# A change to a kernel

A Trainium2 kernel in raw Bass. Each change is traced through the code before it is run; then its result is given, and at the end why.

## The inputs

The reference program's inputs, by name, type and shape:

~~~text
L0_attn_x: float32 [8, 512, 128]
L0_attn_W_rvk: float32 [384, 128]
L0_attn_W_out: float32 [128, 128]
L0_attn_time_decay: float32 [128]
L0_attn_time_first: float32 [128]
L0_ffn_Win: float32 [128, 64]
L0_ffn_bin_: float32 [64]
L0_ffn_W1: float32 [64, 16]
L0_ffn_b1: float32 [64, 16]
L0_ffn_W2: float32 [64, 16]
L0_ffn_b2: float32 [64]
L0_ffn_Wout: float32 [64, 128]
L0_ffn_bout: float32 [128]
L0_c: float32 [8, 128]
L0_wmod: float32 [128, 768]
L1_attn_W_Q: float32 [128, 128]
L1_attn_W_K: float32 [128, 128]
L1_attn_W_V: float32 [128, 128]
L1_attn_W_O: float32 [128, 128]
L1_ffn_w_g: float32 [8, 128]
L1_ffn_c_fc: float32 [8, 128, 512]
L1_ffn_c_proj: float32 [8, 512, 128]
L1_c: float32 [8, 128]
L1_wmod: float32 [128, 768]
L2_attn_W_in: float32 [128, 128]
L2_attn_b_in: float32 [128]
L2_attn_W_qkva: float32 [2048, 128]
L2_attn_b_qkva: float32 [2048]
L2_attn_W_y: float32 [128, 512]
L2_attn_b_y: float32 [128]
L2_attn_W_out: float32 [128, 128]
L2_attn_b_out: float32 [128]
L2_attn_h0_re: float32 [8, 32, 32]
L2_attn_h0_im: float32 [8, 32, 32]
L2_ffn_gate_w: float32 [2, 128]
L2_ffn_w1: float32 [2, 128, 512]
L2_ffn_b1: float32 [2, 512]
L2_ffn_w2: float32 [2, 512, 128]
L2_ffn_b2: float32 [2, 128]
L2_ffn_sw1: float32 [128, 512]
L2_ffn_sb1: float32 [512]
L2_ffn_sw2: float32 [512, 128]
L2_ffn_sb2: float32 [128]
L2_c: float32 [8, 128]
L2_wmod: float32 [128, 768]
L3_attn_Wq: float32 [128, 1024]
L3_attn_Wk: float32 [128, 1024]
L3_attn_Wv: float32 [128, 256]
L3_attn_Wa: float32 [128, 8]
L3_attn_Wb: float32 [128, 8]
L3_attn_Wg: float32 [128, 256]
L3_attn_Wo: float32 [256, 128]
L3_attn_A_log: float32 [8]
L3_attn_dt_bias: float32 [8]
L3_attn_conv_q: float32 [1024, 4]
L3_attn_conv_k: float32 [1024, 4]
L3_attn_conv_v: float32 [256, 4]
L3_attn_o_norm_w: float32 [32]
L3_ffn_W_r: float32 [128, 128]
L3_ffn_W_k: float32 [128, 128]
L3_ffn_W_v: float32 [128, 128]
L3_ffn_mu_r: float32 [128]
L3_ffn_mu_k: float32 [128]
L3_c: float32 [8, 128]
L3_wmod: float32 [128, 768]
~~~

## The kernel

This version passes the check below. Parts that the changes do not touch are left out, as marked.

~~~python
from contextlib import ExitStack
import numpy as np
import concourse.bass as bass
from concourse import mybir
F32 = mybir.dt.float32
U32 = mybir.dt.uint32
ALU = mybir.AluOpType
ACT = mybir.ActivationFunctionType
AX = mybir.AxisListType
C = 128
B = 8
T = 512
# ... lines 13 to 15 left out
LEAST = -37.0
SA, CA, GA, SB_, CB, GB = range(6)
class Steps:
    def __init__(self, steps, stage, counts, unit=1):
        self.steps, self.stage, self.counts, self.unit, self.n = steps, stage, counts, unit, 0
    def did(self, name=None):
        self.n += self.unit
        if name is not None:
            self.counts[self.stage, self.steps.name, name] = self.n
        return self.unit
    def at(self, name):
        return self.counts.get((self.stage, self.steps.name, name), 1)
class Kernel:
    def __init__(self, nc, counts):
        self.nc, self.counts, self.stack, self.w = nc, counts, ExitStack(), {}
# ... lines 31 to 46 stand in the diff
        self.k, self.st, self.tag, self.x, self.h, self.tmp = k, st, tag, x, h, tmp
        self.pc, self.pv = k.ps[:, bank_c, :], k.ps[:, bank_v, :]
        self.shift, self.scale = mod[:, shift:shift + 1], mod[:, scale:scale + 1]
    def tensor(self, e):
        pe, act, dve, pool, _ = self.st
# ... lines 52 to 56 left out
        pe, act, dve, pool, _ = self.st
# ... lines 58 to 64 left out
    def vector(self, e):
        pe, act, dve, pool, _ = self.st
        g = self.tag
        e.wait_ge(act.steps, act.at(g + "rs"))
        e.tensor_tensor(self.tmp[:, 1, :], self.pc, self.tmp[:, 2, :], ALU.mult).then_inc(dve.steps, dve.did())
        e.wait_ge(dve.steps, dve.n)
        e.tensor_scalar(self.h, self.tmp[:, 1, :], self.scale, self.shift, ALU.mult, ALU.add).then_inc(dve.steps, dve.did(g + "h"))
def ts(i, n):
    return slice(i * n, (i + 1) * n)
# ... lines 74 to 89 left out
    pe, act, dve, pool, dma = k.stage("load_" + group)
    with k.nc.Block() as block:
        @block.sync
        def _(e):
            for name in GROUPS[group]:
                e.dma_start(k.w[name][:], a[name]).then_inc(dma.steps, dma.did("all"))
            e.wait_ge(dma.steps, dma.at("all"))
# ... lines 97 to 100 left out
    k.X = k.sb("X", [C, B, T])
    k.eps = k.sb("eps", [C, 1])
    k.mod = k.sb("mod", [C, 4, 6, B])
    k.modb = k.sb("modb", [C, 4, 6])
    st = pe, act, dve, pool, dma = k.stage("load")
# ... lines 106 to 110 left out
        def _(e):
            for name, ap in a.items():
                if name in GROUPS["all"] + GROUPS["modulation"]:
                    e.dma_start(k.w[name][:], ap).then_inc(dma.steps, dma.did())
            e.dma_start(k.X[:], a["x"]).then_inc(dma.steps, dma.did("all"))
            e.wait_ge(dma.steps, dma.at("all"))
        @block.scalar
        def _(e):
            e.wait_ge(dma.steps, dma.at("all"))
            e.activation(cT[:], k.w["cT"][:], ACT.Exp, scale=-1.0).then_inc(act.steps, act.did("exp"))
# ... lines 121 to 148 left out
        def _(e):
            e.wait_ge(dve.steps, dve.at("silu"))
            for l in range(4):
                for s in range(6):
                    i = (l * 6 + s) * B
                    ins = e.matmul(k.ps[:, 0, i:i + B], k.w["wmod"][:, l, ts(s, C)], cT[:, l, :], start=True, stop=True)
            ins.then_inc(pe.steps, pe.did("mod"))
# ... lines 156 to 162 left out
    pe, act, dve, pool, dma = k.stage("wkv_prologue")
    with nc.Block() as block:
        @block.scalar
        def _(e):
            e.activation(k.w_decay[:], k.w["decay"][:], ACT.Exp).then_inc(act.steps, act.did("exp"))
        @block.tensor
        def _(e):
            e.matmul(k.ps[:, 0, 0:1], k.w["Wout0"][0:64, :], k.w["b2_0"][0:64, :], start=True, stop=True).then_inc(pe.steps, pe.did("const"))
# ... lines 171 to 186 left out
        xb, h, ks, er, e1, e2, f1, f2, pm, n1, d1, y = (lanes(name, [C, T]) for name in (
            "xb", "h", "k", "er", "e1", "e2", "f1", "f2", "pm", "n1", "d1", "y"))
        pp, aa, bb = (lanes(name, [C, T + 1]) for name in ("pp", "aa", "bb"))
        tmp, modb = lanes("tmp", [C, 3, T]), lanes("modb", [C, 4, 6])
        e2v, n2 = ([tmp[l][:, i, :] for l in range(2)] for i in range(2))
        hid = k.sb("l0_hid", [C, 8, T], stack=s)
        bank = lambda l, i: k.ps[:, 4 * l + i, :]
# ... lines 194 to 354 left out
def flat(ap):
    return ap.rearrange("p a t -> p (a t)")
# ... lines 357 to 361 left out
        pe, act, dve, pool, dma = k.stage("choose")
        with k.nc.Block() as block:
            @block.tensor
            def _(e):
                for b in range(B):
                    ins = e.matmul(k.ps[0:16, 0, 0:16], qbar[:, b, :], kbar[:, b, :], start=(b == 0), stop=(b == B - 1))
                ins.then_inc(pe.steps, pe.did("score"))
# ... lines 369 to 377 left out
            def _(e):
                e.wait_ge(dve.steps, dve.at("idx"))
                e.dma_start(idx_row[0:1, :].rearrange("a (t s) -> a t s", s=3), idx[:, 0:3]).then_inc(dma.steps, dma.did("row"))
                e.wait_ge(dma.steps, dma.at("row"))
        k.end()
def block_attention(k, q1, k1, v1, idx_row):
    nc = k.nc
    NK, BLOCKS = 96, 4
# ... lines 386 to 396 left out
        scored = k.ps[:, 0:4, 0:4 * NK].rearrange("p g (n k) -> p g n k", k=NK)
# ... lines 398 to 535 left out
        ob, xb, h, tmp, modb = lanes("ob", [C, T]), lanes("xb", [C, T]), lanes("h", [C, T]), lanes("tmp", [C, 3, T]), lanes("modb", [C, 4, 6])
        bank = lambda l, i: k.ps[:, 2 * l + i, :]
# ... lines 538 to 557 left out
                def _(e):
                    for l in range(LANES):
                        e.tensor_copy(ob[l][:], flat(o1[:, batch(l), :])).then_inc(pool.steps, pool.did(f"ob{l}"))
                    for l in range(LANES):
                        e.wait_ge(dve.steps, dve.at(f"n{l}h"))
                        e.tensor_copy(flat(h1[:, batch(l), :]), h[l][:]).then_inc(pool.steps, pool.did())
                @block.scalar
                def _(e):
                    e.preload_act_table_set(EXP_LN)
                    for l in range(LANES):
                        n[l].scalar(e)
                        e.activation(flat(k.X[:, batch(l), :]), xb[l][:], ACT.Copy).then_inc(act.steps, act.did())
# ... lines 570 to 584 left out
def route(k, lg, gate_rows):
    E, NT = 8, B * T // C
    CAP = int(1.25 * B * T * 2 / E)
    nc = k.nc
    with ExitStack() as s:
# ... lines 590 to 600 left out
        rows = k.sb("rt_rows", [C, 2, C], stack=s)
        wide = lambda ap: ap.unsqueeze(2).to_broadcast([C, NT, E])
        pe, act, dve, pool, dma = k.stage("route")
        with nc.Block() as block:
# ... lines 605 to 644 left out
                e.tensor_copy(rows[:].rearrange("p a t -> p (a t)"), k.ps[:, 2, 0:2 * C]).then_inc(dve.steps, dve.did("rows"))
# ... lines 646 to 667 left out
            def _(e):
                e.wait_ge(dve.steps, dve.at("rows"))
                for i in range(2):
# ... lines 671 to 680 stand in the diff
        r = k.sb("ex_r", [C, 2, F, T], stack=s)
        hidden = lambda f: k.ps[:, f, :]
        total = lambda b: k.ps[:, 4 + b % 2, :]
        pe, act, dve, pool, dma = k.stage("experts")
# ... lines 685 to 696 stand in the diff
                    b, x = n // E, n % E
                    if x == 0:
                        e.wait_ge(dma.steps, dma.at(f"root{b}"))
# ... lines 700 to 703 left out
                for n in range(N):
                    if n + 1 < N:
                        scaled(n + 1)
                    for f in range(2):
# ... lines 708 to 715 stand in the diff
            def _(e):
                for n in range(N):
# ... lines 718 to 726 left out
            def _(e):
# ... lines 728 to 733 left out
                def down(n):
# ... lines 735 to 737 left out
                    for f in range(F):
                        if f < 2:
                            e.wait_ge(dve.steps, dve.at(f"r{n}{f}"))
                        else:
# ... lines 742 to 780 stand in the diff
        u, xb, h, rs = (sb(name, [C, T]) for name in ("u", "xb", "h", "rs"))
# ... lines 782 to 788 stand in the diff
        unit = sb("unit_qh", [C, 3, T])
# ... lines 790 to 795 left out
        F = [sb("F0", [C, T]), sb("F1", [C, T // 2]), sb("F2", [C, T // 2])]
        E = [sb("E0", [C, T]), sb("E1", [C, T // 2]), sb("E2", [C, T // 2])]
        F3, E3 = sb("F3", [C, 2, T]), sb("E3_lg", [C, 2, T])
        V = sb("V", [C, 4, 8, 96])
        KT = sb("KT", [C, 2, 4, C])
# ... lines 801 to 803 left out
        P = [k.ps[:, i, :] for i in range(8)]
# ... lines 805 to 809 left out
        def later(ap, n):
            return (ap, ap.rearrange("p r (c x) -> p r c x", c=2)[:, :, :, 8:16], ap[:, :, 16:32])[n]
# ... lines 812 to 816 left out
        def half_of(ap, i, later_half):
            if i == 0:
# ... lines 819 to 840 stand in the diff
                        if what == "center":
                            e.tensor_copy(xb[:], flat(k.X[:, bass.ds(mb, 1), :])).then_inc(pool.steps, pool.did("xb"))
# ... lines 843 to 863 left out
                def _(e):
                    def keys(_):
                        for r in range(2):
                            for i in range(4):
# ... lines 868 to 877 stand in the diff
                                e.wait_ge(pe.steps, pe.n)
                            for part, j, n_ in ((part, j, n_) for part in range(2) for j in range(4) for n_ in range(3)):
                                h4 = (turn_ + n_ // 2) % 4
# ... lines 881 to 894 stand in the diff
                            if j:
                                ins.then_inc(pe.steps, pe.did())
# ... lines 897 to 903 stand in the diff
                    def outputs(i):
# ... lines 905 to 910 left out
                        for turn_ in range(4):
                            for part, second, bank in ((part, second, bank) for part in range(2) for second in range(2) for bank in range(2)):
                                j, h4 = (turn_ + bank) % 4, 2 * bank + second
                                rows, t = ts(j, 32), slice(i * C + 32 * j, i * C + 32 * j + 32)
# ... lines 915 to 919 left out
                        for j, part, h4 in ((j, part, h4) for j in range(4) for part in range(2) for h4 in (0, 2, 1, 3)):
                            t = slice(i * C + 32 * j, i * C + 32 * j + 32)
                            ins = e.matmul(P[4 + h4 // 2][ts(h4 % 2, 64), t], H(4 * i + j, sg)[ts(h4, 32), (slice(32, 96), slice(0, 64))[part]],
                                           qs(sg)[ts(h4, 32), part, t], start=False, stop=(part == 1),
                                           tile_position=(32 * h4, 64 * (h4 % 2)), skip_group_check=True)
# ... lines 925 to 931 stand in the diff
                                         start=True, stop=True).then_inc(pe.steps, pe.did(f"v{x // 2}"))
# ... lines 933 to 955 stand in the diff
                                    e.wait_ge(act.steps, act.at("normed"))
                                e.matmul(P[6 + x % 2], k.w["W_qka"][:, j, ri, mg, :], u[:], start=True, stop=True).then_inc(pe.steps, pe.did(f"p{x}"))
                    def out(what):
# ... lines 959 to 966 left out
                            ins.then_inc(pe.steps, pe.did("yz"))
# ... lines 968 to 974 stand in the diff
                        for pair in range(2):
                            e.activation(y[:, copy_g, pair], P[4 + pair], ACT.Copy).then_inc(act.steps, act.did(f"copy{pair}"))
                    def keys(_):
# ... lines 978 to 985 left out
                    def make(what):
# ... lines 987 to 989 left out
                        elif what == "spread":
# ... lines 991 to 993 left out
                            e.activation(tmp[:, 2, :], tmp[:, 1, :], ACT.Exp, scale=-0.5).then_inc(act.steps, act.did("normed"))
                        elif what == "gate":
                            a = tmp[:, 0, :]
# ... lines 997 to 1004 stand in the diff
                                    if mg == 0 and ri == 0:
                                        e.wait_ge(dve.steps, dve.at("u"))
                                    e.activation((mag, spare)[ri], P[6 + x % 2], ACT.Square, bias=bias).then_inc(act.steps, act.did(f"square{ri}"))
# ... lines 1008 to 1041 left out
                    def out(what):
                        if what == "gate":
                            e.wait_ge(dve.steps, dve.at("yz"))
                            inverse_of_one_plus_exp(gate2[:])
                            e.activation(gate2[:], gate2[:], ACT.Exp, scale=-1.0).then_inc(act.steps, act.did("yz"))
# ... lines 1047 to 1054 stand in the diff
                        e.wait_ge(pe.steps, pe.at(f"s{i}"))
                        if i >= 2:
                            e.wait_ge(pe.steps, pe.at(f"y{i - 2}"))
                        whole = lambda ap: ap.rearrange("p (a x) -> p a x", a=8)
# ... lines 1059 to 1079 stand in the diff
                        if what == "center":
                            e.tensor_copy(k.modb[:], k.mod[:, :, :, bass.ds(mb, 1)].rearrange("p l s a -> p l (s a)")).then_inc(dve.steps, dve.did("modb"))
# ... lines 1082 to 1085 left out
                            e.tensor_scalar(h[:], tmp[:, 1, :], m[:, CA:CA + 1], m[:, SA:SA + 1], ALU.mult, ALU.add).then_inc(dve.steps, dve.did("normed"))
# ... lines 1087 to 1091 left out
                        elif what == "gated":
                            e.wait_ge(act.steps, act.at("z"))
                            e.tensor_tensor(u[:], u[:], tmp[:, 0, :], ALU.mult).then_inc(dve.steps, dve.did("u"))
# ... lines 1095 to 1100 stand in the diff
                        if what == "decays":
                            for plane in (R, I):
                                e.tensor_tensor(unit[:, plane], raw[:, tg, 2, plane - 1], rs[:], ALU.mult).then_inc(dve.steps, dve.did("unit"))
# ... lines 1104 to 1190 left out
                    def out(what):
# ... lines 1192 to 1198 left out
                        elif what == "gated":
                            e.wait_ge(act.steps, act.at("yz"))
                            e.tensor_tensor(h2[:], h2[:], gate2[:], ALU.mult).then_inc(dve.steps, dve.did("gated"))
                        elif what == "last":
# ... lines 1203 to 1210 stand in the diff
            def _(e):
# ... lines 1212 to 1214 left out
                    e.memset(t[:], 0.0).then_inc(dve.steps, dve.did())
# ... lines 1216 to 1231 stand in the diff
        lanes = lambda name, shape: [k.sb(f"m_{name}{l}", shape, stack=s) for l in range(2)]
        xb, h, tmp, masked, modb = (lanes(name, shape) for name, shape in
# ... lines 1234 to 1236 left out
        gate = k.sb("m_gate", [C, C], stack=s)
        bias = k.sb("m_bias", [C, 1], stack=s)
        P = [k.ps[:, i, :] for i in range(8)]
        pe, act, dve, pool, dma = k.stage("mlp2_start")
        with nc.Block() as block:
            @block.vector
            def _(e):
                e.tensor_tensor(dw[:], k.w["gate_w2"][:, 1:2], k.w["gate_w2"][:, 0:1], ALU.subtract).then_inc(dve.steps, dve.did())
                e.tensor_reduce(bias[:], k.w["b2_2"][:], AX.X, ALU.add).then_inc(dve.steps, dve.did())
                e.wait_ge(dve.steps, dve.n)
                e.tensor_copy(gate[:], dw[:, 0:1].to_broadcast([C, C])).then_inc(dve.steps, dve.did())
# ... lines 1248 to 1258 left out
                def _(e):
                    for l in range(2):
                        e.tensor_copy(xb[l][:], flat(k.X[:, batch(l), :])).then_inc(pool.steps, pool.did(f"xb{l}"))
                @block.tensor
                def _(e):
                    def down(i):
                        l, p_, f = order[i]
                        e.wait_ge(act.steps, act.at(f"r{i}"))
                        e.matmul(total(l), k.w["w2_2"][:, p_, f, :], r[:, i % 4, :], start=(i % 12 == 0), stop=(i % 12 == 11)).then_inc(pe.steps, pe.did(f"d{i}"))
# ... lines 1268 to 1312 left out
def delta_rule(k):
    nc = k.nc
    TAPS, NH, NT = 4, 8, 4
    with ExitStack() as s:
# ... lines 1317 to 1319 left out
        xb = k.sb("d_xb", [C, T], stack=s)
        hp = k.sb("d_hp", [C, T + 3], stack=s)
        QK = k.sb("d_QK", [C, 2, NH, T], stack=s)
        KT = k.sb("d_KT", [C, NT, NH, C], stack=s)
        VG = k.sb("d_values_gates", [C, 2, NT, 256], stack=s)
        V, G = VG[:, 0], VG[:, 1]
# ... lines 1326 to 1331 left out
        D = k.sb("d_D", [C, 2, 4, C], stack=s)
# ... lines 1333 to 1335 left out
        F, X, W = (k.sb("d_" + n, [C, 2, 4, 32], stack=s) for n in ("F", "X", "W"))
        rv, zz, ze, o1 = (k.sb("d_" + n, [C, 2, 4, 32], stack=s) for n in ("r", "zz", "ze", "o1"))
        P = [k.ps[:, i, :] for i in range(8)]
        m = k.modb[:, 3, :]
        pe, act, dve, pool, dma = k.stage("delta_start")
        with nc.Block() as block:
            @block.scalar
            def _(e):
                e.activation(neg_a[:], k.w["A_log"][:], ACT.Exp).then_inc(act.steps, act.did("a"))
            @block.vector
            def _(e):
                e.memset(hp[:, 0:3], 0.0).then_inc(dve.steps, dve.did())
                for j in range(TAPS):
                    e.tensor_tensor(w_v[:, j], k.w["Wv3"][:], k.w["conv_v"][:, j], ALU.mult).then_inc(dve.steps, dve.did())
                e.wait_ge(act.steps, act.at("a"))
                e.tensor_scalar(neg_a[:], neg_a[:], -1.0, None, ALU.mult).then_inc(dve.steps, dve.did())
# ... lines 1352 to 1357 left out
                def _(e):
                    src = k.dram["conv_qk"][n].rearrange("(a j) f -> a j f", a=1)
                    e.dma_start(taps, src.to_broadcast([C, TAPS, 8 * C])).then_inc(dma.steps, dma.did("taps"))
                @block.vector
                def _(e):
                    e.wait_ge(dma.steps, dma.at("taps"))
                    for j in range(TAPS):
                        e.tensor_tensor(w_qk[:, j, n], k.w["Wqk3"][:, n], taps[:, j], ALU.mult).then_inc(dve.steps, dve.did())
# ... lines 1366 to 1667 left out
                                e.tensor_tensor(ze[:, u], zz[:, u], wide("end", i, u, 32), ALU.mult).then_inc(dve.steps, dve.did(f"z{n}"))
# ... lines 1669 to 1701 left out
                            e.tensor_tensor(four("end"), four("gtot"), four("gc"), ALU.subtract).then_inc(dve.steps, dve.did("p_gc"))
# ... lines 1703 to 1743 left out
                def _(e):
                    e.wait_ge(pe.steps, pe.at("oT1"))
                    e.activation(OT[:, 1], P[1], ACT.Copy).then_inc(act.steps, act.did("oT"))
# ... lines 1747 to 1766 left out
def channel_mix(k):
    nc = k.nc
    with ExitStack() as s:
        lanes = lambda name, shape: [k.sb(f"c_{name}{l}", shape, stack=s) for l in range(2)]
        xb, dl, xr, xk, kk, rr = (lanes(n, [C, T]) for n in ("xb", "dl", "xr", "xk", "kk", "rr"))
        hp, tmp, modb = lanes("hp", [C, T + 1]), lanes("tmp", [C, 3, T]), lanes("modb", [C, 4, 6])
        bank = lambda l, i: k.ps[:, 4 * l + i, :]
        m = [modb[l][:, 3, :] for l in range(2)]
        with nc.Fori(0, B // 2) as pair:
# ... lines 1776 to 1780 left out
                def _(e):
                    for l in range(2):
                        e.tensor_copy(xb[l][:], flat(k.X[:, batch(l), :])).then_inc(pool.steps, pool.did(f"xb{l}"))
                    for l in range(2):
                        e.wait_ge(act.steps, act.at(f"k{l}"))
                        e.tensor_tensor(kk[l][:], kk[l][:], kk[l][:], ALU.mult).then_inc(pool.steps, pool.did(f"k2{l}"))
# ... lines 1787 to 1836 left out
            k.end()
def build(nc, a, counts, upto=99, first=0):
# ... lines 1839 to 1844 stand in the diff
                load(k, a, "layers01", s)
                wkv_mlp_prologue(k, s)
                q1 = k.sb("q1", [C, B, T], stack=s)
                k1 = k.sb("k1", [C, B, T], stack=s)
                v1 = k.sb("v1", [C, B, T], stack=s)
                qbar = k.sb("qbar", [C, B, 16], stack=s)
# ... lines 1851 to 1857 stand in the diff
                    block_attention(k, q1, k1, v1, idx_row)
# ... lines 1859 to 1869 stand in the diff
                routed_mlp(k)
# ... lines 1871 to 1878 left out
        pe, act, dve, pool, dma = k.stage("store")
        with nc.Block() as block:
            @block.sync
            def _(e):
                e.dma_start(a["out"], k.X[:]).then_inc(dma.steps, dma.did("out"))
                e.wait_ge(dma.steps, dma.at("out"))
# ... lines 1885 to 1933 left out
    s_, t_ = np.arange(C)[:, None] % 32, np.arange(32)[None]
# ... lines 1935 to 1942 left out
    rows = lambda v: c(np.broadcast_to(v[None], (C,) + v.shape))
# ... lines 1944 to 1952 left out
    s_, t_ = np.arange(C)[:, None], np.arange(C)[None]
# ... lines 1954 to 1964 left out
    counts, arrays = {}, layouts(inputs)
# ... lines 1966 to 1975 left out
~~~

## The check

Each version is built for the chip and then run in the instruction-level simulator with its race detector on. The run must end, and the outputs must be finite and agree with the reference within bounds. A version can fail by a data race, a semaphore race, a deadlock, NaN or inf, wrong values, a read of memory that it has not written, or a refusal by the build. The simulator fills memory that was never written with NaN and refuses most reads of bytes that still belong to an earlier tile.

## Change 1, to the kernel above

~~~diff
--- before.py
+++ after.py
@@ -31,16 +31,17 @@
         self.ps = self.stack.enter_context(nc.psum_tensor("ps", [128, 8, 512], F32))
         names = ("tensor_steps", "scalar_steps", "vector_steps", "gpsimd_steps", "dma_steps")
         self.sems = [self.stack.enter_context(nc.semaphore(n)) for n in names]
+        self.slots = [self.stack.enter_context(nc.semaphore(n)) for n in ("up_slot0", "up_slot1", "down_slot0", "down_slot1")]
     def sb(self, name, shape, dt=F32, stack=None):
         return (stack or self.stack).enter_context(self.nc.sbuf_tensor(name, shape, dt))
     def stage(self, name):
         pe, act, dve, pool, dma = (Steps(s, name, self.counts, u) for s, u in zip(self.sems, (1, 1, 1, 1, 16)))
         return pe, act, dve, pool, dma
-    def end(self):
+    def end(self, slots=()):
         with self.nc.Block() as block:
             @block.vector
             def _(v):
-                for s in self.sems:
+                for s in (*self.sems, *slots):
                     v.sem_clear(s)
 class Norm:
     def __init__(self, k, st, tag, bank_c, bank_v, x, h, mod, shift, scale, tmp):
@@ -671,10 +672,10 @@
                     e.dma_start(gate_rows[ts(i, 4), :].rearrange("x (n t) -> (x n) t", t=C), rows[:, i, :]).then_inc(dma.steps, dma.did("rows"))
                 e.wait_ge(dma.steps, dma.at("rows"))
         k.end()
-def experts(k, h1, gate_rows):
+def experts(k, h1, gate_rows, h_rows, batches):
     nc = k.nc
     E, F = 8, 4
-    N = B * E
+    N = batches * E
     with ExitStack() as s:
         root = k.sb("ex_root", [C, 2, E, T], stack=s)
         hs = k.sb("ex_hs", [C, 3, T], stack=s)
@@ -685,12 +686,14 @@
         with nc.Block() as block:
             @block.sync
             def _(e):
-                for b in range(B):
+                for b in range(batches):
                     if b >= 2:
                         e.wait_ge(dve.steps, dve.at(f"hs{8 * b - 9}"))
                     src = gate_rows[:, ts(b, T)].rearrange("(a x) t -> a x t", a=1)
                     e.dma_start(root[:, b % 2], src.to_broadcast([C, E, T])).then_inc(dma.steps, dma.did(f"root{b}"))
                     e.wait_ge(dma.steps, dma.at(f"root{b}"))
+                e.dma_start(h_rows, h1[:]).then_inc(dma.steps, dma.did("h"))
+                e.wait_ge(dma.steps, dma.at("h"))
             @block.vector
             def _(e):
                 def scaled(n):
@@ -708,8 +711,8 @@
                         e.wait_ge(act.steps, act.at(f"r{n}{f}"))
                         e.tensor_tensor(r[:, n % 2, f], r[:, n % 2, f], r[:, n % 2, f], ALU.mult).then_inc(dve.steps, dve.did(f"r{n}{f}"))
                     if n % E == 0 and n or n == N - 1:
-                        b = n // E - 1 if n < N - 1 else B - 1
-                        e.wait_ge(pe.steps, pe.at(f"y{b}"))
+                        b = n // E - 1 if n < N - 1 else batches - 1
+                        e.wait_ge(pe.steps, pe.at(f"d{E * b + E - 1}{F - 1}"))
                         xb = flat(k.X[:, b:b + 1, :])
                         e.scalar_tensor_tensor(xb, total(b), k.mod[:, 1, GB, b:b + 1], xb, ALU.mult, ALU.add).then_inc(dve.steps, dve.did(f"x{b}"))
             @block.scalar
@@ -742,39 +745,16 @@
                             e.wait_ge(act.steps, act.at(f"q{n}{f}"))
                         e.matmul(total(b), k.w["c_proj"][:, x, f, :], r[:, n % 2, f], start=(x == 0 and f == 0),
                                  stop=(x == E - 1 and f == F - 1)).then_inc(pe.steps, pe.did(f"d{n}{f}"))
-                        if x == E - 1 and f == F - 1:
-                            pe.counts[pe.stage, pe.steps.name, f"y{b}"] = pe.n
                 up(0)
                 for n in range(N):
                     if n + 1 < N:
                         up(n + 1)
                     down(n)
         k.end()
-class Silu:
-    def __init__(self, st, tag, psum, bias, out, tmp, ready):
-        self.st, self.tag, self.psum, self.bias, self.out, self.tmp, self.ready = st, tag, psum, bias, out, tmp, ready
-    def vector(self, e):
-        pe, act, dve, pool, _ = self.st
-        g, a = self.tag, self.tmp[:, 0, :]
-        e.wait_ge(pe.steps, pe.at(self.ready))
-        e.tensor_scalar(self.out, self.psum, self.bias, None, ALU.add).then_inc(dve.steps, dve.did())
-        e.wait_ge(dve.steps, dve.n)
-        e.tensor_scalar(a, self.out, LEAST, None, ALU.max).then_inc(dve.steps, dve.did(g + "z"))
-        e.wait_ge(act.steps, act.at(g + "i"))
-        e.tensor_tensor(self.out, self.out, a, ALU.mult).then_inc(dve.steps, dve.did(g + "o"))
-    def scalar(self, e):
-        pe, act, dve, pool, _ = self.st
-        g, a = self.tag, self.tmp[:, 0, :]
-        e.wait_ge(dve.steps, dve.at(g + "z"))
-        e.activation(a, a, ACT.Exp, scale=-1.0).then_inc(act.steps, act.did())
-        e.wait_ge(act.steps, act.n)
-        e.activation(a, a, ACT.Ln, bias=1.0).then_inc(act.steps, act.did())
-        e.wait_ge(act.steps, act.n)
-        e.activation(a, a, ACT.Exp, scale=-1.0).then_inc(act.steps, act.did(g + "i"))
 R, I = 1, 2
 KI, KR = 0, 1
 LOG_MIN = -19.0
-def gla(k):
+def gla(k, a, gate_rows, h_rows):
     nc = k.nc
     with ExitStack() as s:
         sb = lambda name, shape: k.sb("g_" + name, shape, stack=s)
@@ -782,7 +762,11 @@
         tmp = sb("tmp", [C, 3, T])
         mag, spare, ln1 = (tmp[:, i, :] for i in range(3))
         modo = sb("modo", [C, 4, 6])
-        h2, gate2, o2 = (sb(name, [C, T]) for name in ("h2", "gate2", "o2"))
+        h2, gate2, o2 = xb, h, xb
+        modx = sb("modx", [C, 4, 6])
+        hx = sb("hx", [C, T])
+        hs, fc, proj = sb("hs", [C, 2, T]), sb("fc", [C, 2, T]), sb("proj", [C, 2, 4, C])
+        r = sb("hidden", [C, 5, T])
         raw = sb("raw_qka", [C, 2, 3, 2, T])
         Q = [sb("Q0", [C, 3, T]), sb("Q1", [C, 3, T // 2]), sb("Q2", [C, 3, T // 2])]
         K = [sb(f"K{i}", [C, 2, T]) for i in range(3)]
@@ -819,22 +803,46 @@
                 return ap
             return blk(ap, 16 * i)[:, :, 8 * i:] if later_half else blk(ap, 16 * i)[:, :, :8 * i]
         packed = lambda ap, i: ap if i == 0 else blk(ap, 8 * i)
-        ORDER = (("copy", 0), ("keys", 0), ("scores", 0), ("turn", "decays"), ("turn", "values"), ("gains", 0), ("scores", 1), ("make", "center"),
-                 ("sums", 0), ("states", 0), ("gains", 1), ("make", "spread"), ("outputs", 0), ("turn", "run0"), ("make", "normed"), ("scores", 2),
-                 ("sums", 1), ("states", 1), ("make", "hidden"), ("gains", 2), ("outputs", 1), ("turn", "run1"), ("make", "gate"), ("sums", 2),
-                 ("states", 2), ("make", "gated"), ("turn", "blocks"), ("make", "project"), ("scores", 3), ("turn", "carry"), ("gains", 3),
-                 ("outputs", 2), ("make", "units"), ("turn", "turned"), ("sums", 3), ("states", 3), ("out", "hidden"), ("outputs", 3),
-                 ("out", "gate"), ("turn", "split"), ("out", "gated"), ("out", "last"))
+        ORDER = (("copy", 0), ("keys", 0), ("scores", 0), ("turn", "decays"), ("gains", 0), ("make", "center"), ("mlp", 0), ("sums", 0), ("states", 0),
+                 ("make", "spread"), ("mlp", 1), ("outputs", 0), ("make", "normed"), ("turn", "values"), ("mlp", 2), ("scores", 1), ("turn", "run0"),
+                 ("gains", 1), ("mlp", 3), ("make", "hidden"), ("mlp", 4), ("sums", 1), ("states", 1), ("mlp", 5), ("outputs", 1), ("make", "gate"),
+                 ("mlp", 6), ("scores", 2), ("turn", "run1"), ("gains", 2), ("mlp", 7), ("make", "gated"), ("mlp", 8), ("make", "decay"),
+                 ("turn", "blocks"), ("mlp", 9), ("sums", 2), ("states", 2), ("make", "query"), ("outputs", 2), ("mlp", 10), ("scores", 3), ("make", "key"),
+                 ("turn", "carry"), ("gains", 3), ("mlp", 11), ("make", "units"), ("turn", "turned"), ("mlp", 12), ("sums", 3), ("states", 3), ("mlp", 13),
+                 ("make", "logs"), ("out", "hidden"), ("outputs", 3), ("mlp", 14), ("out", "gate"), ("mlp", 15), ("turn", "split"), ("out", "gated"),
+                 ("mlp", 16), ("out", "last"), ("mlp", 17))
+        PAIR = {"decay": (0, 1), "query": (2, 3), "key": (4, 5)}
         PRODUCTS = [(j, ri) for j in (2, 0, 1) for ri in range(2)]
-        def stage(name, copy_g, sg, tg, mb, mg, ob):
+        def stage(name, copy_g, sg, tg, mb, mg, ob, eb, half):
             st = pe, act, dve, pool, dma = k.stage(name)
-            has = {"copy": copy_g is not None, "turn": tg is not None, "make": mg is not None, "out": ob is not None}
+            up_slot, down_slot = ([Steps(x, name, k.counts, 16) for x in k.slots[i:i + 2]] for i in (0, 2))
+            has = {"copy": copy_g is not None, "turn": tg is not None, "make": mg is not None, "out": ob is not None, "mlp": half is not None}
             def in_turn(**does):
                 for what, which in ORDER:
                     if has.get(what, sg is not None) and what in does:
-                        if what != "make" or mg == 0 or which in ("project", "units"):
+                        if what != "make" or mg == 0 or which in ("decay", "query", "key", "units", "logs"):
                             does[what](which)
             with nc.Block() as block:
+                @block.sync
+                def _(e):
+                    if half is not None:
+                        if half == 0:
+                            e.dma_start(hx[:], flat(h_rows[:, bass.ds(eb, 1), :])).then_inc(dma.steps, dma.did("hx"))
+                        for n in range(4):
+                            x = 4 * half + n
+                            if n >= 2:
+                                e.wait_ge(pe.steps, pe.at(f"u{4 * n - 5}"))
+                            root = gate_rows[x:x + 1, bass.ds(eb * T, T)]
+                            e.dma_start(hs[:, n % 2], root.to_broadcast([C, T])).then_inc(up_slot[n % 2].steps, up_slot[n % 2].did())
+                            e.dma_start(fc[:, n % 2], a["c_fc"][:, x, :]).then_inc(up_slot[n % 2].steps, up_slot[n % 2].did(n))
+                            if n >= 2:
+                                e.wait_ge(pe.steps, pe.at(f"d{4 * n - 5}"))
+                            elif n == 1 and half:
+                                e.wait_ge(pe.steps, pe.at("last3"))
+                            e.dma_start(proj[:, n % 2], a["c_proj"][:, x]).then_inc(down_slot[n % 2].steps, down_slot[n % 2].did(n))
+                        if half == 0:
+                            for n in (2, 3):
+                                e.wait_ge(down_slot[n % 2].steps, down_slot[n % 2].at(n))
                 @block.gpsimd
                 def _(e):
                     def make(what):
@@ -868,10 +876,9 @@
                                 ins = e.transpose(P[6 + r][:, ts(i, C)], ks(sg)[:, r, ts(i, C)], k.w["ident"][:])
                             ins.then_inc(pe.steps, pe.did(f"kt{r}"))
                     def scores(i):
-                        odd = i % 2
-                        if i >= 2:
-                            e.wait_ge(dve.steps, dve.at(f"s{i - 2}"))
-                            e.wait_ge(dve.steps, dve.at(f"h{i - 2}"))
+                        if i:
+                            e.wait_ge(dve.steps, dve.at(f"s{i - 1}"))
+                            e.wait_ge(dve.steps, dve.at(f"h{i - 1}"))
                         for turn_ in range(4):
                             if turn_:
                                 ins.then_inc(pe.steps, pe.did())
@@ -881,14 +888,13 @@
                                 t, r = slice(i * C + 32 * j, i * C + 32 * j + 32), ts(h4, 32)
                                 keys_, planes = (K[n_][r, KR, t], slice(1, 3)) if part == 0 else (K[n_][r, KI, t], slice(0, 2))
                                 col = 64 * h4 + (256 if n_ == 1 else 0)
-                                scored = P[2 * odd + n_ // 2][ts(j, 32), col:col + 64].rearrange("p (r x) -> p r x", r=2)
+                                scored = P[n_ // 2][ts(j, 32), col:col + 64].rearrange("p (r x) -> p r x", r=2)
                                 ins = e.matmul(later(scored, n_), keys_, queries(n_, planes, r, 4 * i + j),
                                                start=(turn_ == 0 and part == 0 and n_ != 1), stop=(part == 1),
                                                tile_position=(32 * h4, 32 * j), skip_group_check=True)
                         ins.then_inc(pe.steps, pe.did(f"s{i}"))
                         e.wait_ge(pe.steps, pe.n)
                     def gains(i):
-                        odd = i % 2
                         if i == 0:
                             e.wait_ge(act.steps, act.at("kt1"))
                         for j in range(4):
@@ -897,7 +903,7 @@
                                 e.wait_ge(pe.steps, pe.n)
                             rows = ts(j, 32)
                             for part, h4 in ((part, h4) for part in range(2) for h4 in range(4)):
-                                ins = e.matmul(P[2 * odd + 1][ts(h4, 32), 256 + j * 64:320 + j * 64], KT[rows, (KR, KI)[part], i, ts(h4, 32)],
+                                ins = e.matmul(P[1][ts(h4, 32), 256 + j * 64:320 + j * 64], KT[rows, (KR, KI)[part], i, ts(h4, 32)],
                                                V[rows, i, 4 * sg + h4, (slice(32, 96), slice(0, 64))[part]], start=(part == 0), stop=(part == 1),
                                                tile_position=(32 * j, 32 * h4))
                         ins.then_inc(pe.steps, pe.did(f"g{i}"))
@@ -925,7 +931,9 @@
                         ins.then_inc(pe.steps, pe.did(f"y{i}"))
                     def turn(what):
                         if what == "values":
-                            if sg is not None:
+                            if mg == 0:
+                                e.wait_ge(dve.steps, dve.at("normed"))
+                            elif sg is not None:
                                 e.wait_ge(act.steps, act.at("kt1"))
                             for x in range(4):
                                 e.matmul(P[6 + x // 2][:, ts(x % 2, 256)], u[:, ts(x, C)], k.w["W_v2"][:, ts(tg, 256)],
@@ -933,23 +941,24 @@
                     def make(what):
                         if what == "center":
                             e.wait_ge(pool.steps, pool.at("xb"))
-                            if tg is not None:
-                                e.wait_ge(dve.steps, dve.at("v0"))
+                            if sg is not None:
+                                e.wait_ge(act.steps, act.at("kt1"))
                             e.matmul(P[6], k.w["center"][:], xb[:], start=True, stop=True).then_inc(pe.steps, pe.did("center"))
                         elif what == "spread":
                             e.wait_ge(act.steps, act.at("square"))
-                            if tg is not None:
-                                e.wait_ge(dve.steps, dve.at("v1"))
                             e.matmul(P[7], k.w["mean"][:], tmp[:, 0, :], start=True, stop=True).then_inc(pe.steps, pe.did("spread"))
                         elif what == "hidden":
                             e.wait_ge(dve.steps, dve.at("normed"))
+                            if tg is not None:
+                                e.wait_ge(dve.steps, dve.at("v0"))
                             e.matmul(P[6], k.w["W_in2"][:], h[:], start=True, stop=True).then_inc(pe.steps, pe.did("z"))
-                        elif what == "project":
-                            if mg == 0:
+                        elif what in PAIR:
+                            if what == "decay" and mg == 0:
                                 e.wait_ge(dve.steps, dve.at("u"))
-                            elif tg is not None:
+                            if what == "decay" and tg is not None:
                                 e.wait_ge(dve.steps, dve.at("v1"))
-                            for x, (j, ri) in enumerate(PRODUCTS):
+                            for x in PAIR[what]:
+                                j, ri = PRODUCTS[x]
                                 if x >= 2:
                                     e.wait_ge(act.steps, act.at(f"p{x - 2}"))
                                 elif mg == 0:
@@ -968,7 +977,32 @@
                         elif what == "last":
                             e.wait_ge(dve.steps, dve.at("gated"))
                             e.matmul(P[7], k.w["W_out2"][:], h2[:], start=True, stop=True).then_inc(pe.steps, pe.did("out"))
-                    in_turn(keys=keys, scores=scores, gains=gains, outputs=outputs, turn=turn, make=make, out=out)
+                    def down(i, at_last):
+                        n, f = i // 4, i % 4
+                        if not at_last:
+                            e.wait_ge(act.steps, act.at(f"q{i}"))
+                            if f == 0:
+                                e.wait_ge(down_slot[n % 2].steps, down_slot[n % 2].at(n))
+                        slot = i % 5 if at_last else (16 * half + i) % 5
+                        e.matmul(P[3], proj[:, n % 2, f, :], r[:, slot], start=(half == 0 and i == 0),
+                                 stop=(half == 1 and i == 15 and not at_last)).then_inc(pe.steps, pe.did(f"last{f}" if at_last else f"d{i}"))
+                    def mlp(i):
+                        n, f = i // 4, i % 4
+                        if i < 16:
+                            if f == 0:
+                                e.wait_ge(dve.steps, dve.at(f"hs{n}"))
+                                e.wait_ge(up_slot[n % 2].steps, up_slot[n % 2].at(n))
+                            if i:
+                                e.wait_ge(act.steps, act.at(f"r{i - 1}"))
+                            e.matmul(P[2], fc[:, n % 2, ts(f, C)], hs[:, n % 2], start=True, stop=True).then_inc(pe.steps, pe.did(f"u{i}"))
+                            if i >= 4:
+                                down(i - 4, False)
+                            elif half:
+                                down(12 + i, True)
+                        elif i == 16 and half:
+                            for x in range(12, 16):
+                                down(x, False)
+                    in_turn(keys=keys, scores=scores, gains=gains, outputs=outputs, turn=turn, make=make, out=out, mlp=mlp)
                 @block.scalar
                 def _(e):
                     def copy(_):
@@ -997,8 +1031,9 @@
                             e.wait_ge(dve.steps, dve.at("z"))
                             inverse_of_one_plus_exp(a)
                             e.activation(a, a, ACT.Exp, scale=-1.0).then_inc(act.steps, act.did("z"))
-                        elif what == "project":
-                            for x, (j, ri) in enumerate(PRODUCTS):
+                        elif what in PAIR:
+                            for x in PAIR[what]:
+                                j, ri = PRODUCTS[x]
                                 bias = k.w["b_qka"][:, j, ri, mg:mg + 1]
                                 e.wait_ge(pe.steps, pe.at(f"p{x}"))
                                 if j == 2:
@@ -1047,8 +1082,15 @@
                         elif what == "last":
                             e.wait_ge(pe.steps, pe.at("out"))
                             e.activation(o2[:], P[7], ACT.Identity, bias=k.w["b_out2"][:, 0:1]).then_inc(act.steps, act.did("out"))
+                    def mlp(i):
+                        if i < 16:
+                            slot = (16 * half + i) % 5
+                            e.wait_ge(pe.steps, pe.at(f"u{i}"))
+                            e.activation(r[:, slot], P[2], ACT.Relu).then_inc(act.steps, act.did(f"r{i}"))
+                            e.wait_ge(act.steps, act.n)
+                            e.activation(r[:, slot], r[:, slot], ACT.Square).then_inc(act.steps, act.did(f"q{i}"))
                     e.preload_act_table_set(EXP_LN)
-                    in_turn(copy=copy, keys=keys, make=make, turn=turn, out=out)
+                    in_turn(copy=copy, keys=keys, make=make, turn=turn, out=out, mlp=mlp)
                 @block.vector
                 def _(e):
                     def sums(i):
@@ -1059,21 +1101,21 @@
                         s_ = whole(S[:, i % 2].rearrange("p h r t -> p (h r t)"))
                         t_ = whole(S2[:])
                         msk = lambda n_: k.w["gla_mask"][:, n_:n_ + 1, :].to_broadcast([C, 8, 32])
-                        bank = P[2 * (i % 2)]
+                        bank = P[0]
                         e.tensor_tensor(s_, whole(bank[:, 0:256]), msk(0), ALU.mult).then_inc(dve.steps, dve.did())
                         e.tensor_tensor(later(t_, 1), later(whole(bank[:, 256:512]), 1), later(msk(1), 1), ALU.mult).then_inc(dve.steps, dve.did())
                         e.wait_ge(dve.steps, dve.n)
                         e.tensor_tensor(later(s_, 1), later(s_, 1), later(t_, 1), ALU.add).then_inc(dve.steps, dve.did())
                         e.wait_ge(dve.steps, dve.n)
                         e.wait_ge(pe.steps, pe.at(f"g{i}"))
-                        e.tensor_tensor(later(s_, 2), later(s_, 2), later(whole(P[2 * (i % 2) + 1][:, 0:256]), 2), ALU.add).then_inc(dve.steps, dve.did(f"s{i}"))
+                        e.tensor_tensor(later(s_, 2), later(s_, 2), later(whole(P[1][:, 0:256]), 2), ALU.add).then_inc(dve.steps, dve.did(f"s{i}"))
                     def states(i):
                         e.wait_ge(pe.steps, pe.at(f"g{i}"))
                         for j in range(4):
                             c_ = 4 * i + j
                             new, end = H(c_ + 1, sg), 32 * c_ + 31
                             e.scalar_tensor_tensor(new[:, 32:96], H(c_, sg)[:, 32:96], F3[:, sg, end:end + 1],
-                                                   P[2 * (i % 2) + 1][:, 256 + j * 64:320 + j * 64], ALU.mult, ALU.add).then_inc(dve.steps, dve.did())
+                                                   P[1][:, 256 + j * 64:320 + j * 64], ALU.mult, ALU.add).then_inc(dve.steps, dve.did())
                             e.wait_ge(dve.steps, dve.n)
                             e.tensor_scalar(new[:, 0:32], new[:, 64:96], -1.0, None, ALU.mult).then_inc(dve.steps, dve.did(f"h{i}"))
                     def make(what):
@@ -1095,6 +1137,7 @@
                         elif what == "units":
                             e.wait_ge(act.steps, act.at("square1"))
                             e.scalar_tensor_tensor(mag, mag, 1e-18, spare, ALU.max, ALU.add).then_inc(dve.steps, dve.did("mag"))
+                        elif what == "logs":
                             e.wait_ge(act.steps, act.at("rs"))
                             e.scalar_tensor_tensor(E3[:, mg], E3[:, mg], LOG_MIN, ln1, ALU.max, ALU.subtract).then_inc(dve.steps, dve.did())
                     def turn(what):
@@ -1203,8 +1246,22 @@
                             e.wait_ge(act.steps, act.at("out"))
                             x = flat(k.X[:, bass.ds(ob, 1), :])
                             e.scalar_tensor_tensor(x, o2[:], modo[:, 2, GA:GA + 1], x, ALU.mult, ALU.add).then_inc(dve.steps, dve.did())
-                    in_turn(sums=sums, states=states, make=make, turn=turn, out=out)
-            k.end()
+                    def mlp(i):
+                        if i in (0, 2, 6, 10):
+                            n = (i + 2) // 4
+                            if i == 0 and half == 0:
+                                e.wait_ge(dma.steps, dma.at("hx"))
+                            e.wait_ge(up_slot[n % 2].steps, up_slot[n % 2].at(n))
+                            e.tensor_tensor(hs[:, n % 2], hx[:], hs[:, n % 2], ALU.mult).then_inc(dve.steps, dve.did(f"hs{n}"))
+                        elif i == 15 and half:
+                            e.tensor_copy(modx[:], k.mod[:, :, :, bass.ds(eb, 1)].rearrange("p l s a -> p l (s a)")).then_inc(dve.steps, dve.did("modx"))
+                        elif i == 17 and half:
+                            e.wait_ge(pe.steps, pe.at("d15"))
+                            e.wait_ge(dve.steps, dve.at("modx"))
+                            x = flat(k.X[:, bass.ds(eb, 1), :])
+                            e.scalar_tensor_tensor(x, P[3], modx[:, 1, GB:GB + 1], x, ALU.mult, ALU.add).then_inc(dve.steps, dve.did())
+                    in_turn(sums=sums, states=states, make=make, turn=turn, out=out, mlp=mlp)
+            k.end(k.slots)
         pe, act, dve, pool, dma = k.stage("gla_start")
         with nc.Block() as block:
             @block.vector
@@ -1216,16 +1273,18 @@
                 e.tensor_copy(H0[:, :, 32:96], k.w["h0"][:]).then_inc(dve.steps, dve.did())
                 e.tensor_scalar(H0[:, :, 0:32], k.w["h0"][:, :, 32:64], -1.0, None, ALU.mult).then_inc(dve.steps, dve.did())
         k.end()
-        stage("gla_make", None, None, None, 0, 0, None)
-        stage("gla_turn", None, None, 0, 0, 1, None)
-        stage("gla_scan0_first", None, 0, 1, 1, 0, None)
-        stage("gla_scan1_first", 0, 1, 0, 1, 1, None)
-        with nc.Fori(1, B - 1) as b:
-            stage("gla_scan0", 1, 0, 1, b + 1, 0, b - 1)
-            stage("gla_scan1", 0, 1, 0, b + 1, 1, None)
-        stage("gla_scan0_last", 1, 0, 1, None, None, B - 2)
-        stage("gla_scan1_last", 0, 1, None, None, None, None)
-        stage("gla_out_last", 1, None, None, None, None, B - 1)
+        stage("gla_make", None, None, None, 0, 0, None, 1, 0)
+        stage("gla_turn", None, None, 0, 0, 1, None, 1, 1)
+        stage("gla_scan0_first", None, 0, 1, 1, 0, None, 2, 0)
+        stage("gla_scan1_first", 0, 1, 0, 1, 1, None, 2, 1)
+        with nc.Fori(1, B - 2) as b:
+            stage("gla_scan0", 1, 0, 1, b + 1, 0, b - 1, b + 2, 0)
+            stage("gla_scan1", 0, 1, 0, b + 1, 1, None, b + 2, 1)
+        stage("gla_scan0_late", 1, 0, 1, B - 1, 0, B - 3, None, None)
+        stage("gla_scan1_late", 0, 1, 0, B - 1, 1, None, None, None)
+        stage("gla_scan0_last", 1, 0, 1, None, None, B - 2, None, None)
+        stage("gla_scan1_last", 0, 1, None, None, None, None, None, None)
+        stage("gla_out_last", 1, None, None, None, None, B - 1, None, None)
 def routed_mlp(k):
     nc = k.nc
     with ExitStack() as s:
@@ -1839,6 +1898,8 @@
     k = Kernel(nc, counts)
     k.dram = a
     with k.stack:
+        gate_rows = nc.dram_tensor("gate_rows", (8, B * T), F32).ap()
+        h_rows = nc.dram_tensor("h_rows", (C, B, T), F32).ap()
         load_weights(k, a)
         if first <= 0:
             with ExitStack() as s:
@@ -1851,7 +1912,6 @@
                 kbar = k.sb("kbar", [C, B, 16], stack=s)
                 idx_row = k.sb("idx_row", [1, 48], U32, stack=s)
                 lg = k.sb("router_logits", [C, B, 32], stack=s)
-                gate_rows = nc.dram_tensor("gate_rows", (8, B * T), F32).ap()
                 layer0(k, q1, k1, v1, qbar, kbar)
                 if upto >= 1:
                     choose_blocks(k, qbar, kbar, idx_row)
@@ -1859,11 +1919,11 @@
                     attention_out(k, q1, k1, lg)
                 if upto >= 2:
                     route(k, lg, gate_rows)
-                    experts(k, k1, gate_rows)
+                    experts(k, k1, gate_rows, h_rows, 1)
         if first <= 3 <= upto:
             with ExitStack() as s:
                 load(k, a, "gla", s)
-                gla(k)
+                gla(k, a, gate_rows, h_rows)
         if first <= 4 <= upto:
             with ExitStack() as s:
                 load(k, a, "mlp2", s)
~~~

### Trace

1. The diff, hunk by hunk.
 - `Kernel`: four new semaphores, `self.slots`; `end` can clear them.
 - `experts`: `batches` replaces `B`; one DMA of `h1` to `h_rows`; the `y{b}` wait becomes `d{E*b+E-1}{F-1}`.
 - `Silu` is removed; `gla` takes `a, gate_rows, h_rows`.
 - `gla` buffers: `h2, gate2, o2 = xb, h, xb`; new `modx`, `hx`, `hs`, `fc`, `proj`, `r`.
 - `ORDER` rewritten, with "mlp" 0..17; "project" split into decay/query/key; "logs" split from "units".
 - New sync queue; scores and gains confined to P[0], P[1]; mlp in P[2] (up) and P[3] (down).
 - Waits moved in values, center, spread, hidden, decay. Stage calls gain `eb, half`. `gate_rows` and `h_rows` become wider DRAM tensors.

2. `experts` with one batch: N = 8. At n = 7, `n == N - 1` gives b = 0 and waits `d73`. The removed `y0` was `pe.n` just after that same `did`, so the value is equal. The `h_rows` DMA is waited on in the same queue, and `k.end()` follows. X[0] is complete and the rest is left for `gla`.

3. Which batches does `gla` update, and when? `gla_make` and `gla_turn` have eb = 1, halves 0 and 1; the update of X[1] is at mlp 17 of `gla_turn`. `gla_scan0_first` copies mb = 1 afterwards. The first pair then updates X[2]; the loop has b = 1..5, mb = 2..6, eb = 3..7; the late pair reads mb = 7. Each X[mb] is finished one pair earlier. ob runs 0..4, then 5, 6, 7; no batch is missed and no stage writes the batch that it copies.

4. Slot semaphores. n = 0 issues `hs` and `fc` on up_slot0: 16 + 16, so `at(0)` = 32, the full total of both transfers. The Trainium skill (DMA page) warns that transfers sharing a semaphore can meet an early wait; could n = 2 meet the wait for 32? It is issued after `wait_ge(pe.steps, pe.at("u3"))`; u0 follows PE's own wait on the slot and `hs0`, which follows DVE's wait. Both have passed. n = 2 reaches 64, awaited in full. Likewise proj n = 2 is issued after d3, after `down(0)` has waited 16.

5. Are all slot transfers done before the clear? Half 1 waits for proj 3 in `down(12)` at mlp 16. Half 0 does not run those, but sync itself waits `for n in (2, 3)`. `hx` is awaited by DVE. The clear stands in a later Block and uses `k.end(k.slots)` in every stage. Closed.

6. Could the sync queue deadlock? n = 2 needs u3, then d3; n = 3 needs u7, then d7. PE computes u3 at mlp 3, d3 and u7 at mlp 7, d7 at mlp 11. DVE asks for hs2 at mlp 6 (needs u3) and hs3 at mlp 10 (needs d3 and u7). PE needs proj 2 at mlp 12 and proj 3 at mlp 16. In half 1, n = 1 has `hs` and `fc` issued before it waits `last3`, produced at mlp 3, and proj 1 is needed at mlp 8. All point backwards.

7. Buffers across halves. `proj[:, 1]` keeps n = 3 of half 0; `last0..last3` read it, and the overwrite waits `last3`. `proj[:, 0]` held n = 2, read by d8..d11 in the earlier stage. `r`: half 0's i = 12..15 lie in slots 2, 3, 4, 0. Half 1's r0 writes slot 1; r1 writes slot 2 after u1, which PE issues after last0; r2, r3, r4 write 3, 4, 0 after last1, last2, last3. In the middle, r5 of half 0 reuses slot 0 after u5, while d0 is in mlp 4. The TensorE page says matmuls complete in program order, so waiting on u_i covers the preceding down.

8. P[2]: u_i waits `r{i-1}`; Relu waits u_i; Square is in place after `e.wait_ge(act.steps, act.n)`. P[3]: `start` only for half 0, i = 0; 12 downs, then four last, then 16 in half 1, in total 32, equal to 8 experts times 4. `stop` is at d15 of half 1. DVE reads after `pe.at("d15")`. No printed line of the scan still uses P[2] or P[3]; a partial sum outlives the stage end, and a semaphore clear does not touch PSUM.

9. Scores lose double buffering. `scores(i)` waits `s{i-1}` and `h{i-1}`; in `ORDER` sums and states 0 precede scores 1, 1 precede scores 2, 2 precede scores 3. DVE reads P[0] while PE may run gains into P[1]: another bank. DVE reads P[1] only after `g{i}`; the next write of P[1] is after `h`. `sums(i)` still waits `y{i-2}`: outputs 0 is before sums 2, outputs 1 before sums 3.

10. P[6] and P[7]. Center now precedes values, so it waits `kt1`, which covers spread too. Values with mg = 0 waits `normed`, the end of the norm's use of those banks. Hidden waits `v0`, decay waits `v1`; query waits p0, p1, key waits p2, p3. With mg = 1 in the scan stages, values waits `kt1`, and decay follows through v1. In `gla_make` tg is None and nothing earlier is live.

11. Values reads `u` from the previous stage. Is it overwritten first? The new `u` comes from z, whose matmul is later on PE than the values matmuls. Closed.

12. Aliases. `xb` is read by the center matmul, `h` by z; the `yz` matmul comes later on PE. ACT writes `gate2` after `dve.at("yz")`, and `o2` after `pe.at("out")`, which has finished reading `h2`. The lines that first write `h2` are left out; their visible result is `yz`, after the matmul of that name. The next pool write to `xb` is in another Block.

13. "logs" after "turned": E3[:, mg] is the other group than tg in the scan stages. Whether a turn step uses `tmp` between units and logs, or between decay and units, is in left-out lines. `r`, `a` and `x` reused inside nested functions are local there, so `r[:, slot]` and `a["c_fc"]` resolve to the outer names.

14. Operands: `gate_rows[x:x+1, ds(eb*T, T)]` is one row broadcast as a source, which the DMA page permits; modx and hx are written before use. DMAs touch SBUF and DRAM only, and DVE reads one PSUM operand in the final update. Space: removed 6 KiB, added about 24 KiB; the total cannot be formed as weights and other buffers are left out.

15. Weighing: every printed access has an ordering line. The riskiest is the carry of four downs across the half, closed by `pe.at("last3")`, the five-slot `r` and sync's wait on down slots. Remaining doubt is space and left-out turn lines. The forecast is a pass.

Verdict before the run: it passes the check (chance of passing: 77 in 100).

### Result

The version passed the check. It also gave the right result on a Trainium2 chip.

## Why change 1 passed

A near version failed with a semaphore race:

~~~text
SemaphoreRace: DVE (I-3431) waits for semaphore $104 dma_steps >= 16, which can be met by SP (I-3212) (incremented it to 16) and also by SP (I-3218) (incremented it to 112): on hardware the wait may pass after either.
~~~

From that version to this one (the hunks that bear on the fault; 4 others are left out):

~~~diff
--- before.py
+++ after.py
@@ -32,4 +32,5 @@
         names = ("tensor_steps", "scalar_steps", "vector_steps", "gpsimd_steps", "dma_steps")
         self.sems = [self.stack.enter_context(nc.semaphore(n)) for n in names]
+        self.slots = [self.stack.enter_context(nc.semaphore(n)) for n in ("up_slot0", "up_slot1", "down_slot0", "down_slot1")]
     def sb(self, name, shape, dt=F32, stack=None):
         return (stack or self.stack).enter_context(self.nc.sbuf_tensor(name, shape, dt))
@@ -815,4 +816,5 @@
         def stage(name, copy_g, sg, tg, mb, mg, ob, eb, half):
             st = pe, act, dve, pool, dma = k.stage(name)
+            up_slot, down_slot = ([Steps(x, name, k.counts, 16) for x in k.slots[i:i + 2]] for i in (0, 2))
             has = {"copy": copy_g is not None, "turn": tg is not None, "make": mg is not None, "out": ob is not None, "mlp": half is not None}
             def in_turn(**does):
@@ -832,12 +834,14 @@
                                 e.wait_ge(pe.steps, pe.at(f"u{4 * n - 5}"))
                             root = gate_rows[x:x + 1, bass.ds(eb * T, T)]
-                            e.dma_start(hs[:, n % 2], root.to_broadcast([C, T])).then_inc(dma.steps, dma.did(f"root{n}"))
-                            e.dma_start(fc[:, n % 2], a["c_fc"][:, x, :]).then_inc(dma.steps, dma.did(f"fc{n}"))
+                            e.dma_start(hs[:, n % 2], root.to_broadcast([C, T])).then_inc(up_slot[n % 2].steps, up_slot[n % 2].did())
+                            e.dma_start(fc[:, n % 2], a["c_fc"][:, x, :]).then_inc(up_slot[n % 2].steps, up_slot[n % 2].did(n))
                             if n >= 2:
                                 e.wait_ge(pe.steps, pe.at(f"d{4 * n - 5}"))
                             elif n == 1 and half:
                                 e.wait_ge(pe.steps, pe.at("last3"))
-                            e.dma_start(proj[:, n % 2], a["c_proj"][:, x]).then_inc(dma.steps, dma.did(f"proj{n}"))
-                        e.wait_ge(dma.steps, dma.at("proj3"))
+                            e.dma_start(proj[:, n % 2], a["c_proj"][:, x]).then_inc(down_slot[n % 2].steps, down_slot[n % 2].did(n))
+                        if half == 0:
+                            for n in (2, 3):
+                                e.wait_ge(down_slot[n % 2].steps, down_slot[n % 2].at(n))
                 @block.gpsimd
                 def _(e):
@@ -977,6 +983,6 @@
                             e.wait_ge(act.steps, act.at(f"q{i}"))
                             if f == 0:
-                                e.wait_ge(dma.steps, dma.at(f"proj{n}"))
-                        slot = (11 + i) % 5 if at_last else (16 * half + i) % 5
+                                e.wait_ge(down_slot[n % 2].steps, down_slot[n % 2].at(n))
+                        slot = i % 5 if at_last else (16 * half + i) % 5
                         e.matmul(P[3], proj[:, n % 2, f, :], r[:, slot], start=(half == 0 and i == 0),
                                  stop=(half == 1 and i == 15 and not at_last)).then_inc(pe.steps, pe.did(f"last{f}" if at_last else f"d{i}"))
@@ -986,5 +992,5 @@
                             if f == 0:
                                 e.wait_ge(dve.steps, dve.at(f"hs{n}"))
-                                e.wait_ge(dma.steps, dma.at(f"fc{n}"))
+                                e.wait_ge(up_slot[n % 2].steps, up_slot[n % 2].at(n))
                             if i:
                                 e.wait_ge(act.steps, act.at(f"r{i - 1}"))
@@ -1246,5 +1252,5 @@
                             if i == 0 and half == 0:
                                 e.wait_ge(dma.steps, dma.at("hx"))
-                            e.wait_ge(dma.steps, dma.at(f"root{n}"))
+                            e.wait_ge(up_slot[n % 2].steps, up_slot[n % 2].at(n))
                             e.tensor_tensor(hs[:, n % 2], hx[:], hs[:, n % 2], ALU.mult).then_inc(dve.steps, dve.did(f"hs{n}"))
                         elif i == 15 and half:
~~~

The easiest place to break was DVE's `e.wait_ge(dma.steps, dma.at("hx"))`, value 16. It holds because the `hx` load is the only transfer left on `dma.steps` in a half 0 stage. The weight and root loads now count on `up_slot` and `down_slot`.

In the near version all of them incremented `dma.steps`. Counted in half 0: hx 16, root0 32, fc0 48, proj0 64, root1 80, fc1 96, proj1 112. The message's 16 and 112 fit hx (I-3212, likely) and proj1 (I-3218, likely), six ids apart. SP issues these seven with no wait between, so later loads could lift the count to 16 before `hx` has landed.

The message says that the wait may pass after either increment; the rule is in the Trainium skill's DMA page: engines finish independently, and a later transfer in flight on the same semaphore can fill the count that a wait expects from an earlier one.

The slot semaphores keep to it. `hs` and `fc` of n = 0 share one, but both waits ask for 32, their whole sum; n = 2 is issued only after `u3`, which follows those waits. `proj` of n = 2 follows `d3`, behind PE's wait for 16.

The trace in hindsight. The forecast was right. Step 4 decided it: it raised the early wait on a shared semaphore and closed it with the totals 32 and 64 and the waits on `u3` and `d3`. What it left unargued is the wait that the near run tripped on: step 5 says only that "`hx` is awaited by DVE", without noting that `hx` is alone on `dma.steps`. Step 15 ranks the carried downs as riskiest. The near version also had a wrong slot there: `(11 + i) % 5` gives slot 3 for i = 12, where half 0 wrote slot 2. Its message reports only the semaphore race, which that line does not touch.

Two details are wrong. Step 1 calls `gate_rows` and `h_rows` wider: `gate_rows` keeps its shape `(8, B * T)` and only moves to an outer scope, and `h_rows` is new. Step 11 says that `u` is from the previous stage: the printed write of `u` is in "gated", which runs only with mg = 0, so in a later mg = 0 stage the `u` that values reads is two stages old.

Steps 11, 12 and 13 rest partly on left-out lines (first writes of `u` and `h2`, uses of `tmp` in the turn steps). The pass settles the space doubt of step 14 and, for these runs, the left-out uses.

To carry over. When DMA loads are prefetched on one queue, list for each wait every transfer that may be in flight on its semaphore; the wait is sound only if its value counts each of them that is ordered neither after the wait nor after the increments it counts, so give each buffer slot its own semaphore and issue the next load after that slot's wait has passed.
